# A change to a kernel

A Trainium2 kernel in raw Bass. Each change is traced through the code before it is run; then its result is given, and at the end why.

## The kernel

This version passes the check below. Parts that the changes do not touch are left out, as marked.

~~~python
from contextlib import ExitStack
import concourse.bass as bass
from concourse import mybir
F32 = mybir.dt.float32
BF16 = mybir.dt.bfloat16
I32 = mybir.dt.int32
U32 = mybir.dt.uint32
ALU = mybir.AluOpType
ACT = mybir.ActivationFunctionType
AX = mybir.AxisListType.X
P = 128
EPS = 1e-5
EPS_DEN = 1e-6
RSQRT_MAGIC = float(0x5F3759DF)
def live(index, count):
    return not isinstance(index, int) or 0 <= index < count
def at_least(eng, sem, count):
    if not isinstance(count, int) or count > 0:
        eng.wait_ge(sem, count)
def run_steps(eng, body, first, lo, hi, last, unroll, ring):
    assert (hi - lo) % unroll == 0 and unroll % ring == 0
    for s in range(first, last):
        body(s, s % ring)
def run_quads(eng, body, first, lo, hi, last):
    assert (hi - lo) % 2 == 0
    for q in range(first, last):
        for k in range(4):
            body(q, k, q % 2)
def tiles(first, count=1):
    return bass.ds(first, count) if not isinstance(first, int) else slice(first, first + count)
def flat(ap):
    return ap.rearrange("p a b -> p (a b)")
class Series:
    def __init__(self, eng, sem, base):
        self.eng, self.sem, self.count = eng, sem, base
    def done(self, ins):
        ins.then_inc(self.sem, 1)
        self.count = self.count + 1
    def wait(self):
        at_least(self.eng, self.sem, self.count)
# ... lines 41 to 70 left out
RSTD_STEPS = 13
BIAS_AT = 10
NORMS_IN_STEP = (5, 5, 4)
ALLOC_STEPS = 17
def finish(steps):
    for ins in steps:
        pass
    return ins
def build(nc, x, wq, wk, wv, wo, bq, bk, bv, bo, w_router_t, gate_up, down, w_gate_t, w_up_t, w_down_t, out):
    B, S, D = x.shape
    NH = 16
    HD = D // NH
    E = w_router_t.shape[1]
    F = w_gate_t.shape[1]
    FC = F // P
    NTOK = B * S
    NT = NTOK // P
    TPB = S // P
    ST = (NTOK + E * (P - 1)) // P
    GT = 4
    NG = NT // GT
    QUADS = -(-ST // 4)
    GD = GT * D
    KVW = NH * HD * HD
    CW = D + NH
    assert D == P and TPB == 2 and NT % GT == 0
    RW = 2 * D + 4
    SCALE, SHIFT, TOKEN = 2 * D, 2 * D + 1, 2 * D + 2
    x_dram = x.rearrange("b s d -> (b s) d").rearrange("(t p) d -> p t d", p=P)
    out_rows = out.rearrange("b s d -> (b s) d")
    sorted_rows = nc.dram_tensor("sorted_rows", (ST * P, RW), F32, kind="Internal").ap()
    sorted_tiles = sorted_rows.rearrange("(j p) d -> p j d", p=P)
    cleared_rows = sorted_rows.rearrange("(p j) d -> p j d", p=P)
    with ExitStack() as ctx:
        def sb(name, shape, dt=F32):
            return ctx.enter_context(nc.sbuf_tensor(name, shape, dt))
        def sem(name):
            return ctx.enter_context(nc.semaphore(name))
# ... lines 109 to 111 left out
        ident = sb("ident", [P, P])
        upto = sb("upto", [P, P])
# ... lines 114 to 118 left out
        head_start = sb("head_start", [P, CW])
        in_head = sb("in_head", [P, CW])
        head_mask = sb("head_mask", [P, CW])
# ... lines 122 to 141 left out
        neg = sb("neg", [P, 2, 2 * D])
        ex = sb("ex", [P, 2, 2 * D])
        rl = sb("rl", [P, 2, 2 * D])
        qk = sb("qk", [P, 4, 2 * D])
        vv = sb("vv", [P, 2, CW])
        qT = sb("qT", [P, D])
        carry = sb("carry", [P, CW])
        kv = sb("kv", [P, 4, KVW])
        zq = sb("zq", [P, D])
        den = sb("den", [P, NH])
        rden = sb("rden", [P, NH])
        prod = sb("prod", [P, KVW])
        num = sb("num", [P, D])
        att = sb("att", [P, 2, D])
        attT = sb("attT", [P, D])
        rstd2 = sb("rstd2", [P, 2, GT * (NG + 1)])
# ... lines 158 to 175 left out
        given = sb("given", [P, E])
# ... lines 177 to 197 left out
        nmean3 = sb("nmean3", [P, 2, 4])
        yn = sb("yn", [P, 4, D])
        token_i = sb("token_i", [P, ST], I32)
        pair = [ctx.enter_context(nc.psum_tensor(f"banks{2 * i}", [P, 1024], F32)) for i in range(4)]
        bank = [pair[i // 2][:, 512 * (i % 2):512 * (i % 2 + 1)] for i in range(8)]
        CHUNKS = [(0, 4), (4, 12), (12, NT)]
        s_x = [sem(f"x_loaded{i}") for i in range(len(CHUNKS))]
        s_w = sem("attention_weights_loaded")
# ... lines 206 to 208 left out
        s_iota = sem("indices_written")
        s_const = sem("constants_written")
# ... lines 211 to 225 left out
        s_v = sem("v_ready")
        s_qk = sem("qk_ready")
        s_kv = sem("kv_ready")
        s_z = sem("z_summed")
        s_q_t = sem("q_transposed")
        s_qT = sem("qT_ready")
        s_carried = sem("carry_multiplied")
        s_s = sem("state_summed")
        s_chain = sem("attention_steps")
        s_recip = sem("denominator_inverted")
        s_att = sem("att_ready")
        s_att_t = sem("att_transposed")
# ... lines 238 to 280 left out
        s_fin = sem("output_ready")
        s_fin_last = sem("last_outputs_ready")
        s_out = sem("output_stored")
        CH = 6
        Z_READ, S_READ = [2, 1], [3, 2]
        SN = RSTD_STEPS + 1
        EXTRA, MAINS_FROM = 2, 12
        SQ = RSTD_STEPS + 1
        NORM_STEPS = [4, 3, 2, 1]
        ADDED_BY_POOL = 4 * (QUADS - 2)
        ps_qkv = [bank[0], bank[1]]
        ps_s = [pair[1], pair[2]]
        ps_xT, ps_o = bank[6], bank[7]
        ps_t2, ps_r, ps_y2, ps_rank = bank[6], bank[0], bank[1], bank[7]
        ps_g, ps_u = [bank[2], bank[3]], [bank[4], bank[5]]
# ... lines 296 to 299 left out
        def _(sp):
            for c, (t0, t1) in enumerate(CHUNKS):
                sp.dma_start(rows[:, t0:t1, 0:D], x_dram[:, t0:t1, :]).then_inc(s_x[c], 16)
                if c == 0:
                    for n, w in enumerate((wq, wk, wv)):
                        sp.dma_start(w_qkv[:, n * D:(n + 1) * D], w).then_inc(s_w, 16)
                    sp.dma_start(w_o[:], wo).then_inc(s_w, 16)
            sp.dma_start(w_r[:], w_router_t).then_inc(s_w2, 16)
            sp.dma_start(w_g[:], w_gate_t).then_inc(s_w2, 16)
            sp.dma_start(w_u[:], w_up_t).then_inc(s_w2, 16)
            sp.dma_start(w_d[:], w_down_t.rearrange("(c f) h -> f c h", f=P)).then_inc(s_w2, 16)
            sp.wait_ge(s_zero, 1)
            for j in range(0, ST, ST - NT):
                n = min(ST - NT, ST - j)
                sp.dma_start(cleared_rows[:, j:j + n, :], rows[:, NT:NT + n, :]).then_inc(s_cleared, 16)
            for e in range(0, E, 4):
                sp.dma_start(w_exp[:, e:e + 4, :],
                             gate_up[e:e + 4].rearrange("e h f -> h e f")).then_inc(s_wexp, 16)
                for c in range(FC):
                    sp.dma_start(w_exp_down[:, e:e + 4, c, :],
                                 down[e:e + 4, c * P:(c + 1) * P].rearrange("e f h -> f e h")).then_inc(s_wexp, 16)
            sp.wait_ge(s_scattered, 16 * NT)
            quads = [(q, min(q + 4, ST)) for q in range(0, ST, 4)]
            for n, (j0, j1) in enumerate(quads):
                if n >= 4:
                    sp.wait_ge(s_quad[n % 4], 16 * (n // 4))
                    sp.sem_inc(s_loaded, 1)
                sp.dma_start(rows[:, j0:j1, :], sorted_tiles[:, j0:j1, :]).then_inc(s_quad[n % 4], 16)
            for n in range(len(quads), len(quads) + 4):
                sp.wait_ge(s_quad[n % 4], 16 * (n // 4))
                sp.sem_inc(s_loaded, 1)
        @block.gpsimd
        def _(pool):
            whole = dict(allow_small_or_imprecise_dtypes=True)
            nc.gpsimd.iota(col_index[:], [[1, P]], 0, 0, **whole).then_inc(s_iota, 1)
            nc.gpsimd.iota(row_index[:], [[0, 1]], 0, 1, **whole).then_inc(s_iota, 1)
            nc.gpsimd.iota(row_index_less[:], [[0, 1]], 1 - HD, 1, **whole)
            nc.gpsimd.iota(head_start[:, 0:D].rearrange("p (h d) -> p h d", h=NH), [[HD, NH], [0, HD]], 0, 0, **whole)
            nc.gpsimd.iota(head_start[:, D:CW], [[HD, NH]], 0, 0, **whole).then_inc(s_iota, 1)
            nc.gpsimd.iota(row_start[:], [[0, 1]], 0, P, **whole).then_inc(s_iota, 1)
            nc.gpsimd.memset(rows[:, NT:ST, :], 0.0).then_inc(s_zero, 1)
            nc.gpsimd.iota(rows[:, 0:NT, TOKEN], [[-P, NT]], NTOK, -1, **whole)
            nc.gpsimd.memset(rows[:, 0:NT, TOKEN + 1], 0.0)
            nc.gpsimd.memset(bias_rows[:], 0.0).then_inc(s_bias_clear, 1)
            def step1(t, u):
                pool.wait_ge(s_elu, 2 * (t + 1))
                at_least(pool, s_att, t - 3)
                nc.gpsimd.tensor_tensor(qk[:, u, :], ex[:, u % 2, :], rl[:, u % 2, :], ALU.add).then_inc(s_qk, 1)
                pool.wait_ge(s_qk, t + 1)
                pool.wait_ge(s_v, t + 1)
                at_least(pool, s_s, t - 2)
                k = qk[:, u, D:2 * D].rearrange("p (h o d) -> p h o d", h=NH, o=1).to_broadcast([P, NH, HD, HD])
                v = vv[:, u % 2, 0:D].rearrange("p (h m o) -> p h m o", h=NH, o=1).to_broadcast([P, NH, HD, HD])
                nc.gpsimd.tensor_tensor(kv[:, u, :].rearrange("p (h m d) -> p h m d", h=NH, m=HD),
                                        k, v, ALU.mult).then_inc(s_kv, 1)
            run_steps(pool, step1, 0, 4, 28, NT, 8, 4)
            for g in range(NG):
                u = g % 2
                own = slice(GT * g, GT * (g + 1))
                pool.wait_ge(s_tanh, g + 1)
                nc.gpsimd.tensor_scalar(score[:, u, :], half_tanh[:], 0.5, 0.5,
                                        ALU.mult, ALU.add).then_inc(s_score, 1)
                pool.wait_ge(s_score, g + 1)
                pos = slice(GT * (g + 1), GT * (g + 2))
                nc.gpsimd.tensor_tensor(rows[:, own, SCALE], rstd2[:, 0, pos], score[:, u, :],
                                        ALU.mult).then_inc(s_scale, 1)
                nc.gpsimd.tensor_tensor(rows[:, own, SHIFT], nmean2[:, 0, pos], score[:, u, :],
                                        ALU.mult).then_inc(s_scale, 1)
                pool.wait_ge(s_scale, 2 * g + 2)
                pool.wait_ge(s_sh_out, g + 1)
                pool.wait_ge(s_slot, g + 1)
                if g == 0:
                    pool.wait_ge(s_cleared, 16 * len(range(0, ST, ST - NT)))
                for t in range(GT * g, GT * (g + 1)):
                    nc.gpsimd.indirect_dma_start(
                        out=sorted_rows, out_offset=bass.IndirectOffsetOnAxis(ap=slot_i[:, t:t + 1], axis=0),
                        in_=rows[:, t, :], in_offset=None).then_inc(s_scattered, 16)
            for j in range(ST + 1):
                if j < ADDED_BY_POOL:
                    r = flat(rows[:, j:j + 1, 0:D])
                    pool.wait_ge(s_yn, j + 1)
                    nc.gpsimd.tensor_tensor(r, r, yn[:, j % 4, :], ALU.add).then_inc(s_fin, 1)
                if j > 0:
                    if j <= ADDED_BY_POOL:
                        pool.wait_ge(s_fin, j)
                    else:
                        pool.wait_ge(s_fin_last, j - ADDED_BY_POOL)
                    nc.gpsimd.indirect_dma_start(
                        out=out_rows, out_offset=bass.IndirectOffsetOnAxis(ap=token_i[:, j - 1:j], axis=0),
                        in_=rows[:, j - 1, 0:D], in_offset=None,
                        bounds_check=NTOK - 1, oob_is_err=False).then_inc(s_out, 16)
            pool.wait_ge(s_out, 16 * ST)
        @block.scalar
        def _(act):
            for n, b in enumerate((bq, bk, bv, bo)):
                act.dma_start(bias[:, n * D:(n + 1) * D],
                               b.rearrange("(o d) -> o d", o=1).to_broadcast([P, D])).then_inc(s_bias, 16)
            def bias_row(n):
                if n:
                    act.wait_ge(s_bias_left, n)
                nc.scalar.copy(bias_part[:, n, :], (bias_left if n else bias)[:]).then_inc(s_bias_part, 1)
                act.wait_ge(s_bias_part, n + 1)
                row = slice(32 * n, 32 * n + 1)
                nc.scalar.copy(bias_rows[row, :], bias_part[row, n, :]).then_inc(s_bias_rows, 1)
# ... lines 404 to 407 left out
            def step1(t, u):
                if live(t + 4, NT):
                    at = t + 4
                    act.wait_ge(s_norm1, len(CHUNKS) if not isinstance(t, int) else
                                1 + max(c for c, (t0, _) in enumerate(CHUNKS) if t0 <= at))
                    at_least(act, s_xn_t, t + 3)
                    nc.scalar.activation(xn[:, u % 2, :], flat(rows[:, tiles(at), 0:D]), ACT.Identity,
                                         bias=nm1[:, tiles(at)], scale=rs1[:, tiles(at)]).then_inc(s_xn, 1)
                if live(t + 3, NT):
                    act.wait_ge(s_xn_t, t + 4)
                    at_least(act, s_qkv, t + 2)
                    if u % 2 and live(t, NT):
                        act.wait_ge(s_q_t, t + 1)
                    nc.scalar.copy(xnT[:, (u + 3) % 2, :], ps_xT[:, 0:D]).then_inc(s_xnT, 1)
                if isinstance(t, int) and t == -3:
                    bias_row(2)
                if u % 2 and live(t, NT):
                    act.wait_ge(s_q_t, t + 1)
                    at_least(act, s_carried, t - 1)
                    nc.scalar.copy(qT[:], ps_xT[:, D:2 * D]).then_inc(s_qT, 2)
                if live(t - 2, NT):
                    act.wait_ge(s_att_t, t - 1)
                    at_least(act, s_y, t - 2)
                    nc.scalar.copy(attT[:], ps_o[:, 0:D]).then_inc(s_attT, 1)
                if live(t + 2, NT):
                    act.wait_ge(s_qkv, t + 3)
                    at_least(act, s_qk, t + 1)
                    nc.scalar.activation(neg[:, u % 2, :], ps_qkv[u % 2][:, 0:2 * D], ACT.Relu, scale=-1.0).then_inc(s_neg, 1)
                    nc.scalar.activation(rl[:, u % 2, :], ps_qkv[u % 2][:, 0:2 * D], ACT.Relu).then_inc(s_elu, 1)
                    act.wait_ge(s_neg, t + 3)
                    nc.scalar.activation(ex[:, u % 2, :], neg[:, u % 2, :], ACT.Exp, scale=-1.0).then_inc(s_elu, 1)
                    at_least(act, s_kv, t + 1)
                    nc.scalar.copy(vv[:, u % 2, 0:D], ps_qkv[u % 2][:, 2 * D:3 * D]).then_inc(s_v, 1)
                if live(t - 2, NT):
                    act.wait_ge(s_y, t - 1)
                    nc.scalar.copy(flat(rows[:, tiles(t - 2), D:2 * D]), ps_o[:, D:2 * D]).then_inc(s_y_out, 1)
            def step2(s, u):
                if live(s, NG):
                    for f in range(FC):
                        act.wait_ge(s_gu, 2 * s + 1 + f)
                        at_least(act, s_h, 2 * s - 1 + f)
                        nc.scalar.activation(silu_g[:, f, :], ps_g[f][:], ACT.Silu).then_inc(s_silu, 1)
                if live(s + 1, NG):
                    act.wait_ge(s_xm_t, s + 2)
                    at_least(act, s_logit, s)
                    nc.scalar.copy(xmT[:, (u + 1) % 2, :], ps_t2[:]).then_inc(s_xmT, 1)
                if live(s + 3, NG):
                    act.wait_ge(s_norm2, s + 4)
                    for k in range(GT):
                        c = tiles(GT * (s + 3) + k)
                        ins = nc.scalar.activation(
                            ya[:, (u + 1) % 2, k * D:(k + 1) * D], flat(rows[:, c, D:2 * D]),
                            ACT.Identity, bias=nmean2[:, 1, c], scale=rstd2[:, 1, c])
                        if k % 2:
                            ins.then_inc(s_ya, 1)
                if live(s + 2, NG):
                    act.wait_ge(s_norm2, s + 4)
                    at_least(act, s_xm_t, s + 1)
                    for k in range(GT):
                        c = tiles(GT * (s + 3) + k)
                        ins = nc.scalar.activation(
                            xm[:, u % 2, k * D:(k + 1) * D], flat(rows[:, tiles(GT * (s + 2) + k), 0:D]),
                            ACT.Identity, bias=nmean2[:, 0, c], scale=rstd2[:, 0, c])
                    ins.then_inc(s_xm, 1)
                if live(s, NG):
                    act.wait_ge(s_top, s + 1)
                    at_least(act, s_score, s)
                    nc.scalar.activation(half_tanh[:], top[:, u, :], ACT.Tanh, scale=0.5).then_inc(s_tanh, 1)
                    act.wait_ge(s_sh, s + 1)
                    nc.scalar.copy(rows[:, tiles(GT * s, GT), D:2 * D],
                                   ps_y2[:].rearrange("p (t d) -> p t d", d=D)).then_inc(s_sh_out, 1)
# ... lines 479 to 511 left out
        def _(dve):
# ... lines 513 to 515 left out
            def stats_of(t0, t1):
                for t in range(t0, t1):
                    yield nc.vector.bn_stats(stats[:, t, :], rows[:, t, 0:D])
            def norm_chunk(c, series):
                r = slice(*CHUNKS[c])
                return rstd_steps(nc, series, [stats[:, r, n] for n in range(6)], D,
                                  [scratch1[:, n, r] for n in range(4)], rs1[:, r], nm1[:, r])
# ... lines 523 to 543 left out
            def left_of_bias(n):
                dve.wait_ge(s_bias_part, n + 1)
                if n:
                    dve.wait_ge(s_bias_left, n)
                nc.vector.tensor_tensor(bias_left[:], (bias_left if n else bias)[:], bias_part[:, n, :],
                                        ALU.subtract).then_inc(s_bias_left, 1)
# ... lines 550 to 567 left out
            def first_step1(t, u):
                if isinstance(t, int) and t <= 2:
                    step1(t, u, norms_of_last_chunk(t), 1)
                else:
                    step1(t, u)
            def norms_of_last_chunk(t):
                for n in range(NORMS_IN_STEP[t]):
                    ins = next(last_norms)
                    if t == 2 and n == NORMS_IN_STEP[t] - 1:
                        ins.then_inc(s_norm1, 1)
                    yield ins
            def step1(t, u, others=iter(()), between=3):
                def other(count=between):
                    for _ in range(count):
                        next(others, None)
                multiplied = S_READ[u % 2]
                if live(t, NT):
                    dve.wait_ge(s_z, t + 1)
                    nc.vector.tensor_tensor(zq[:], ps_qkv[u % 2][:, 3 * D:4 * D], qk[:, u, 0:D],
                                            ALU.mult).then_inc(s_chain, 1)
                    other()
                if u % 2 == 0 and live(t, NT):
                    nc.vector.tensor_tensor(carry[:], ps_qkv[0][:, 0:CW], head_mask[:], ALU.mult).then_inc(s_chain, 1)
                    other()
                if live(t - 1, NT):
                    dve.wait_ge(s_chain, CH * (t - 1) + S_READ[1 - u % 2] + 3)
                    nc.vector.reciprocal(rden[:], rden[:]).then_inc(s_recip, 1)
                    other()
                if live(t, NT):
                    dve.wait_ge(s_s, t + 1)
                    nc.vector.tensor_tensor(
                        prod[:].rearrange("p (h m d) -> p h m d", h=NH, m=HD),
                        ps_s[u % 2][:].rearrange("p (h m d) -> p h m d", h=NH, m=HD),
                        qk[:, u, 0:D].rearrange("p (h o d) -> p h o d", h=NH, o=1).to_broadcast([P, NH, HD, HD]),
                        ALU.mult).then_inc(s_chain, 1)
                    other()
                if live(t - 1, NT):
                    dve.wait_ge(s_recip, t)
                    dve.wait_ge(s_chain, CH * t)
                    at_least(dve, s_att_t, t - 2)
                    nc.vector.tensor_tensor(att[:, 1 - u % 2, :].rearrange("p (h m) -> p h m", h=NH),
                                            num[:].rearrange("p (h m) -> p h m", h=NH),
                                            rden[:].rearrange("p (h o) -> p h o", o=1).to_broadcast([P, NH, HD]),
                                            ALU.mult).then_inc(s_att, 1)
                    other()
                if live(t, NT):
                    dve.wait_ge(s_chain, CH * t + Z_READ[u % 2])
                    nc.vector.tensor_reduce(den[:], zq[:].rearrange("p (h d) -> p h d", h=NH), AX,
                                            ALU.add).then_inc(s_chain, 1)
                    other()
                    dve.wait_ge(s_chain, CH * t + multiplied)
                    at_least(dve, s_att, t)
                    nc.vector.tensor_reduce(num[:], prod[:].rearrange("p (n d) -> p n d", d=HD), AX,
                                            ALU.add).then_inc(s_chain, 1)
                    other()
                    dve.wait_ge(s_chain, CH * t + multiplied + 1)
                    if u % 2 == 0:
                        nc.vector.tensor_scalar(rden[:], den[:], EPS_DEN, None, ALU.add).then_inc(s_chain, 1)
                        other()
                    else:
                        dve.wait_ge(s_carried, t + 1)
                        nc.vector.scalar_tensor_tensor(out=rden[:], in0=den[:], scalar=EPS_DEN,
                                                       in1=ps_xT[:, 3 * D:2 * D + CW],
                                                       op0=ALU.add, op1=ALU.add).then_inc(s_chain, 1)
                        other()
                        dve.wait_ge(s_chain, CH * t + multiplied + 2)
                        nc.vector.tensor_tensor(num[:], num[:], ps_xT[:, 2 * D:3 * D], ALU.add).then_inc(s_chain, 1)
                        other()
                other(99)
            def slot_steps(g, u):
                dve.wait_ge(s_rank, g + 1)
                last, now = 1 - u, u
                sr = Series(dve, s_alloc, ALLOC_STEPS * g)
                tensor, scalar, fused = nc.vector.tensor_tensor, nc.vector.tensor_scalar, nc.vector.scalar_tensor_tensor
                def wide(ap):
                    return ap.rearrange("p (o e) -> p o e", o=1).to_broadcast([P, GT, E])
                ranks = ps_rank[:, 0:GT * E].rearrange("p (t e) -> p t e", e=E)
                totals = ps_rank[:, GT * E:(GT + 1) * E]
                yield sr.done(tensor(taken[:, now, :], taken[:, last, :], totals, ALU.add))
                yield sr.done(tensor(room_left[:], room[:, last, :], taken[:, last, :], ALU.subtract))
                yield sr.done(tensor(shift_taken[:], shift[:, last, :], taken[:, last, :], ALU.add))
                sr.wait()
                yield sr.done(fused(out=need[:], in0=taken[:, now, :], scalar=float(P - 1), in1=room[:, last, :],
                                    op0=ALU.add, op1=ALU.subtract))
                yield sr.done(tensor(in_new[:], ranks, wide(room_left[:]), ALU.is_ge))
                yield sr.done(tensor(slot_of[:], ranks, wide(shift_taken[:]), ALU.add))
                sr.wait()
                yield sr.done(scalar(need[:], need[:], 7, 7, ALU.logical_shift_right, ALU.logical_shift_left))
                sr.wait()
                yield sr.done(nc.vector.tensor_tensor_scan(given[:], ones[:, 0:E], need[:], 0.0, ALU.mult, ALU.add))
                yield sr.done(tensor(room[:, now, :], room[:, last, :], need[:], ALU.add))
                sr.wait()
                ends = flat(all_ends[:, tiles(g + 1), :])
                yield sr.done(scalar(ends, given[:], flat(all_ends[:, tiles(g), E - 1:E]), None, ALU.add))
                sr.wait()
                yield sr.done(tensor(shift_new[:], ends, room[:, now, :], ALU.subtract))
                sr.wait()
                yield sr.done(tensor(shift_gain[:], shift_new[:], shift[:, last, :], ALU.subtract))
                sr.wait()
                yield sr.done(tensor(in_new[:], in_new[:], wide(shift_gain[:]), ALU.mult))
                yield sr.done(fused(out=moved[:], in0=need[:], scalar=0.0, in1=shift_gain[:],
                                    op0=ALU.is_gt, op1=ALU.mult))
                sr.wait()
                yield sr.done(tensor(slot_of[:], slot_of[:], in_new[:], ALU.add))
                yield tensor(shift[:, now, :], shift[:, last, :], moved[:], ALU.add)
                sr.wait()
                yield sr.done(tensor(slot_of[:], slot_of[:], chosen[:, now, :, :], ALU.mult))
                sr.wait()
                yield sr.done(nc.vector.tensor_reduce(slot[:], slot_of[:], AX, ALU.add))
                sr.wait()
                yield nc.vector.tensor_copy(slot_i[:, tiles(GT * g, GT)], slot[:]).then_inc(s_slot, 1)
            def h_and_choice_steps(s, u):
                logits = ps_r[:, 0:GT * E].rearrange("p (k e) -> p k e", e=E)
                def h(f):
                    dve.wait_ge(s_silu, 2 * s + 1 + f)
                    at_least(dve, s_sh, s)
                    return nc.vector.tensor_tensor(hT[:, f, :], silu_g[:, f, :], ps_u[f][:], ALU.mult).then_inc(s_h, 1)
# ... lines 685 to 743 left out
            def step2(s, u):
                slots = slot_steps(s - 1, 1 - u) if live(s - 1, NG) else iter(())
                mains = h_and_choice_steps(s, u) if live(s, NG) else iter(())
                for n, ins in enumerate(prepare_steps(s, u)):
                    for _ in range(EXTRA if n == GT - 1 else 1):
                        next(slots, None)
                    if n >= MAINS_FROM and (n - MAINS_FROM) % 2 == 0:
                        next(mains, None)
                for ins in slots:
                    pass
                for ins in mains:
                    pass
# ... lines 756 to 774 left out
                def norm_step(count=1):
                    for _ in range(count):
                        next(norms3["steps"], None)
# ... lines 778 to 817 left out
            def norm_quad(q, n, norm, parity):
                dve.wait_ge(s_stats3, min(4 * q, ST) if isinstance(q, int) else 4 * q)
                for ins in rstd_steps(nc, norm, [stats3[:, 0:n, k] for k in range(6)], D,
                                      [scratch3[:, k, 0:n] for k in range(4)], rstd3[:, parity, 0:n],
                                      nmean3[:, parity, 0:n]):
                    last = ins
                    yield ins
                norm.done(last)
                c = tiles(4 * (q - 1), n)
                yield nc.vector.tensor_scalar(token_i[:, c], rows[:, c, TOKEN], -1.0, float(NTOK),
                                              ALU.mult, ALU.add)
            run_quads(dve, step3, -1, 3, 11, QUADS + 2)
        @block.tensor
        def _(pe):
            def step1(t, u):
                odd = u % 2
                if live(t, NT):
                    pe.wait_ge(s_qk, t + 1)
                    pe.wait_ge(s_v, t + 1)
                    if isinstance(t, int) and t == 0:
                        pe.wait_ge(s_const, 4)
                    ins = nc.tensor.matmul(ps_qkv[u % 2][:, 3 * D:4 * D], upto[:], qk[:, u, D:2 * D],
                                           start=True, stop=True)
                    if not odd:
                        ins = nc.tensor.matmul(ps_qkv[0][:, 0:CW], qk[:, u, D:2 * D], vv[:, 0, :],
                                               start=True, stop=True)
                    ins.then_inc(s_z, 1)
                    pe.wait_ge(s_kv, t + 1)
                    at_least(pe, s_chain, CH * (t - 2) + S_READ[odd])
                    for half in range(2):
                        cols = slice(half * 512, (half + 1) * 512)
                        ins = nc.tensor.matmul(ps_s[u % 2][:, cols], upto[:], kv[:, u, cols], start=True, stop=True)
                    ins.then_inc(s_s, 1)
                if not odd and live(t - 1, NT):
                    pe.wait_ge(s_chain, CH * t)
                if live(t + 3, NT):
                    pe.wait_ge(s_xn, t + 4)
                    at_least(pe, s_xnT, t + 3)
                    nc.tensor.transpose(ps_xT[:, 0:D], xn[:, (u + 3) % 2, :], ident[:]).then_inc(s_xn_t, 1)
                if odd and live(t, NT):
                    nc.tensor.transpose(ps_xT[:, D:2 * D], qk[:, u, 0:D], ident[:]).then_inc(s_q_t, 2)
                if live(t - 2, NT):
                    pe.wait_ge(s_att, t - 1)
                    at_least(pe, s_y_out, t - 2)
                    nc.tensor.transpose(ps_o[:, 0:D], att[:, u % 2, :], ident[:]).then_inc(s_att_t, 1)
                if live(t + 2, NT):
                    pe.wait_ge(s_xnT, t + 3)
                    if isinstance(t, int) and t == -2:
                        pe.wait_ge(s_const, 2)
                        pe.wait_ge(s_bias_rows, 3)
                        pe.wait_ge(s_w, 64)
                    at_least(pe, s_chain, CH * t + Z_READ[odd])
                    nc.tensor.matmul(ps_qkv[u % 2][:, 0:3 * D], ones_bf[:], bias_rows[:, 0:3 * D],
                                     start=True, stop=False)
                    nc.tensor.matmul(ps_qkv[u % 2][:, 0:3 * D], xnT[:, u % 2, :], w_qkv[:],
                                     start=False, stop=True).then_inc(s_qkv, 1)
                if live(t - 2, NT):
                    pe.wait_ge(s_attT, t - 1)
                    nc.tensor.matmul(ps_o[:, D:2 * D], ones_bf[:], bias_rows[:, 3 * D:4 * D],
                                     start=True, stop=False)
                    nc.tensor.matmul(ps_o[:, D:2 * D], attT[:], w_o[:], start=False, stop=True).then_inc(s_y, 1)
                if odd and live(t, NT):
                    pe.wait_ge(s_qT, t + 1)
                    pe.wait_ge(s_chain, CH * (t - 1) + Z_READ[0])
                    nc.tensor.matmul(ps_xT[:, 2 * D:2 * D + CW], qT[:], carry[:], start=True, stop=True
                                     ).then_inc(s_carried, 2)
            pe.wait_ge(s_const, 1)
            run_steps(pe, step1, -3, 4, 28, NT + 2, 8, 4)
            def step2(s, u):
                def gate_up_of(f):
                    if live(s, NG):
                        at_least(pe, s_h, 2 * s - 1 + f)
                        nc.tensor.matmul(ps_g[f][:], w_g[:, f * P:(f + 1) * P], xmT[:, u % 2, :],
                                         start=True, stop=True)
                        nc.tensor.matmul(ps_u[f][:], w_u[:, f * P:(f + 1) * P], xmT[:, u % 2, :],
                                         start=True, stop=True).then_inc(s_gu, 1)
                if live(s, NG):
                    pe.wait_ge(s_xmT, s + 1)
                gate_up_of(0)
                if live(s, NG):
                    at_least(pe, s_chosen, s)
                    for k in range(GT):
                        ins = nc.tensor.matmul(ps_r[:, k * E:(k + 1) * E], xmT[:, u % 2, k * P:(k + 1) * P],
                                               w_r[:], start=True, stop=True)
                    ins.then_inc(s_logit, 1)
                gate_up_of(1)
                if live(s + 1, NG):
                    pe.wait_ge(s_xm, s + 2)
                    at_least(pe, s_xmT, s + 1)
                    for k in range(GT):
                        ins = nc.tensor.transpose(ps_t2[:, k * P:(k + 1) * P],
                                                  xm[:, (u + 1) % 2, k * D:(k + 1) * D], ident[:])
                    ins.then_inc(s_xm_t, 1)
                def rank():
                    n = GT * E
                    pick = chosen[:, u, :, :].rearrange("p k e -> p (k e)")
                    pe.wait_ge(s_chosen, s + 1)
                    nc.tensor.matmul(ps_rank[:, 0:n], before_bf[:], pick, start=True, stop=False)
                    for k in range(1, GT):
                        nc.tensor.matmul(ps_rank[:, k * E:n], ones_bf[:], pick[:, 0:n - k * E],
                                         start=False, stop=k == GT - 1)
                    for k in range(GT):
                        ins = nc.tensor.matmul(ps_rank[:, n:n + E], ones_bf[:], pick[:, k * E:(k + 1) * E],
                                               start=k == 0, stop=k == GT - 1)
                    ins.then_inc(s_rank, 1)
                if isinstance(s, int) and s == NG - 1:
                    rank()
                if live(s, NG):
                    pe.wait_ge(s_h, 2 * s + 2)
                    at_least(pe, s_sh_out, s)
                    for k in range(GT):
                        for f in range(FC):
                            ins = nc.tensor.matmul(ps_y2[:, k * D:(k + 1) * D], hT[:, f, k * P:(k + 1) * P],
                                                   w_d[:, f, :], start=f == 0, stop=f == FC - 1)
                    ins.then_inc(s_sh, 1)
                if live(s, NG) and not (isinstance(s, int) and s == NG - 1):
                    rank()
            pe.wait_ge(s_w2, 64)
            pe.wait_ge(s_const, 7)
            pe.wait_ge(s_xnT, NT)
            pe.wait_ge(s_chain, CH * NT)
            step2(-1, 1)
            pe.wait_ge(s_chain, CH * NT)
            pe.wait_ge(s_y_out, NT)
            run_steps(pe, step2, 0, 1, 7, NG, 2, 2)
            pe.wait_ge(s_tile_rank, 1)
            nc.tensor.matmul(ps_turn[0:1, 0:P], tile_rank[:], ident[:], start=True, stop=True).then_inc(s_tile_row, 1)
            def step3(q, u, parity):
                j = 4 * q + u
                if live(j, ST):
                    e = pe.value_load(tile_expert[0:1, tiles(j)], min_val=0, max_val=E - 1)
                if live(j + 3, ST):
                    pe.wait_ge(s_xs, j + 4)
                    at_least(pe, s_xsT, j + 3)
                    nc.tensor.transpose(ps_xs[:, 0:D], xs[:, (u + 1) % 2, :], ident[:]).then_inc(s_xs_t, 1)
                if live(j + 2, ST):
                    pe.wait_ge(s_xsT, j + 3)
# ... lines 955 to 972 left out
_INS = ["x", "wq", "wk", "wv", "wo", "bq", "bk", "bv", "bo", "w_router_t", "gate_up", "down",
        "w_gate_t", "w_up_t", "w_down_t"]
def kernel(**inputs):
    import numpy as np
    import concourse.bacc as bacc
    from concourse.bass_utils import run_bass_kernel_spmd
    given = {n: np.asarray(a) for n, a in inputs.items()}
    laid = {
        "x": given["L0_attn_x"],
        "wq": given["L0_attn_Wq"], "wk": given["L0_attn_Wk"], "wv": given["L0_attn_Wv"], "wo": given["L0_attn_Wo"],
        "bq": given["L0_attn_bq"], "bk": given["L0_attn_bk"], "bv": given["L0_attn_bv"], "bo": given["L0_attn_bo"],
        "w_router_t": given["L0_ffn_w_router"].T, "gate_up": given["L0_ffn_gate_up_proj"],
        "down": given["L0_ffn_down_proj"], "w_gate_t": given["L0_ffn_w_gate"].T,
        "w_up_t": given["L0_ffn_w_up"].T, "w_down_t": given["L0_ffn_w_down"].T,
# ... lines 987 to 989 left out
    for name in _INS:
        a = np.ascontiguousarray(laid[name])
        arrays[f"in_{name}"] = a
        args.append(nc.dram_tensor(f"in_{name}", a.shape, mybir.dt.from_np(a.dtype), kind="ExternalInput").ap())
    out = nc.dram_tensor("out_0", laid["x"].shape, F32, kind="ExternalOutput").ap()
# ... lines 995 to 998 left out
~~~

## The check

Each version is built for the chip and then run in the instruction-level simulator with its race detector on. The run must end, and the outputs must be finite and agree with the reference within bounds. A version can fail by a data race, a semaphore race, a deadlock, NaN or inf, wrong values, a read of memory that it has not written, or a refusal by the build. The simulator fills memory that was never written with NaN and refuses most reads of bytes that still belong to an earlier tile.

## Change 1, to the kernel above

~~~diff
--- before.py
+++ after.py
@@ -142,16 +142,14 @@
         neg = sb("neg", [P, 2, 2 * D])
         ex = sb("ex", [P, 2, 2 * D])
         rl = sb("rl", [P, 2, 2 * D])
-        qk = sb("qk", [P, 4, 2 * D])
         vv = sb("vv", [P, 2, CW])
         qT = sb("qT", [P, D])
         carry = sb("carry", [P, CW])
-        kv = sb("kv", [P, 4, KVW])
-        zq = sb("zq", [P, D])
+        kvq = sb("kvq", [P, 4, KVW + 2 * D])
         den = sb("den", [P, NH])
         rden = sb("rden", [P, NH])
-        prod = sb("prod", [P, KVW])
-        num = sb("num", [P, D])
+        prod = sb("prod", [P, KVW + D])
+        sums = sb("sums", [P, 2, CW])
         att = sb("att", [P, 2, D])
         attT = sb("attT", [P, D])
         rstd2 = sb("rstd2", [P, 2, GT * (NG + 1)])
@@ -198,8 +196,10 @@
         nmean3 = sb("nmean3", [P, 2, 4])
         yn = sb("yn", [P, 4, D])
         token_i = sb("token_i", [P, ST], I32)
-        pair = [ctx.enter_context(nc.psum_tensor(f"banks{2 * i}", [P, 1024], F32)) for i in range(4)]
-        bank = [pair[i // 2][:, 512 * (i % 2):512 * (i % 2 + 1)] for i in range(8)]
+        trio = [ctx.enter_context(nc.psum_tensor(f"banks{3 * i}", [P, 1536], F32)) for i in range(2)]
+        last_two = ctx.enter_context(nc.psum_tensor("banks6", [P, 1024], F32))
+        bank = [trio[i // 3][:, 512 * (i % 3):512 * (i % 3 + 1)] for i in range(6)]
+        bank += [last_two[:, 0:512], last_two[:, 512:1024]]
         CHUNKS = [(0, 4), (4, 12), (12, NT)]
         s_x = [sem(f"x_loaded{i}") for i in range(len(CHUNKS))]
         s_w = sem("attention_weights_loaded")
@@ -231,7 +231,11 @@
         s_qT = sem("qT_ready")
         s_carried = sem("carry_multiplied")
         s_s = sem("state_summed")
-        s_chain = sem("attention_steps")
+        s_carry = sem("state_masked")
+        s_prod = sem("state_times_q")
+        s_sums = sem("head_sums_ready")
+        s_added = sem("carried_added")
+        s_den = sem("denominator_ready")
         s_recip = sem("denominator_inverted")
         s_att = sem("att_ready")
         s_att_t = sem("att_transposed")
@@ -281,15 +285,14 @@
         s_fin = sem("output_ready")
         s_fin_last = sem("last_outputs_ready")
         s_out = sem("output_stored")
-        CH = 6
-        Z_READ, S_READ = [2, 1], [3, 2]
+        Z0, K0, Q0 = KVW, KVW, KVW + D
         SN = RSTD_STEPS + 1
         EXTRA, MAINS_FROM = 2, 12
         SQ = RSTD_STEPS + 1
         NORM_STEPS = [4, 3, 2, 1]
         ADDED_BY_POOL = 4 * (QUADS - 2)
-        ps_qkv = [bank[0], bank[1]]
-        ps_s = [pair[1], pair[2]]
+        ps_s = [trio[0][:, 0:KVW + D], trio[1][:, 0:KVW + D]]
+        ps_qkv = [trio[0][:, KVW + D:KVW + 4 * D], trio[1][:, KVW + D:KVW + 4 * D]]
         ps_xT, ps_o = bank[6], bank[7]
         ps_t2, ps_r, ps_y2, ps_rank = bank[6], bank[0], bank[1], bank[7]
         ps_g, ps_u = [bank[2], bank[3]], [bank[4], bank[5]]
@@ -301,7 +304,7 @@
             for c, (t0, t1) in enumerate(CHUNKS):
                 sp.dma_start(rows[:, t0:t1, 0:D], x_dram[:, t0:t1, :]).then_inc(s_x[c], 16)
                 if c == 0:
-                    for n, w in enumerate((wq, wk, wv)):
+                    for n, w in enumerate((wk, wq, wv)):
                         sp.dma_start(w_qkv[:, n * D:(n + 1) * D], w).then_inc(s_w, 16)
                     sp.dma_start(w_o[:], wo).then_inc(s_w, 16)
             sp.dma_start(w_r[:], w_router_t).then_inc(s_w2, 16)
@@ -334,8 +337,8 @@
             nc.gpsimd.iota(col_index[:], [[1, P]], 0, 0, **whole).then_inc(s_iota, 1)
             nc.gpsimd.iota(row_index[:], [[0, 1]], 0, 1, **whole).then_inc(s_iota, 1)
             nc.gpsimd.iota(row_index_less[:], [[0, 1]], 1 - HD, 1, **whole)
-            nc.gpsimd.iota(head_start[:, 0:D].rearrange("p (h d) -> p h d", h=NH), [[HD, NH], [0, HD]], 0, 0, **whole)
-            nc.gpsimd.iota(head_start[:, D:CW], [[HD, NH]], 0, 0, **whole).then_inc(s_iota, 1)
+            nc.gpsimd.iota(head_start[:].rearrange("p (m h) -> p m h", h=NH), [[0, HD + 1], [HD, NH]], 0, 0,
+                           **whole).then_inc(s_iota, 1)
             nc.gpsimd.iota(row_start[:], [[0, 1]], 0, P, **whole).then_inc(s_iota, 1)
             nc.gpsimd.memset(rows[:, NT:ST, :], 0.0).then_inc(s_zero, 1)
             nc.gpsimd.iota(rows[:, 0:NT, TOKEN], [[-P, NT]], NTOK, -1, **whole)
@@ -344,13 +347,14 @@
             def step1(t, u):
                 pool.wait_ge(s_elu, 2 * (t + 1))
                 at_least(pool, s_att, t - 3)
-                nc.gpsimd.tensor_tensor(qk[:, u, :], ex[:, u % 2, :], rl[:, u % 2, :], ALU.add).then_inc(s_qk, 1)
+                nc.gpsimd.tensor_tensor(kvq[:, u, K0:K0 + 2 * D], ex[:, u % 2, :], rl[:, u % 2, :],
+                                        ALU.add).then_inc(s_qk, 1)
                 pool.wait_ge(s_qk, t + 1)
                 pool.wait_ge(s_v, t + 1)
-                at_least(pool, s_s, t - 2)
-                k = qk[:, u, D:2 * D].rearrange("p (h o d) -> p h o d", h=NH, o=1).to_broadcast([P, NH, HD, HD])
-                v = vv[:, u % 2, 0:D].rearrange("p (h m o) -> p h m o", h=NH, o=1).to_broadcast([P, NH, HD, HD])
-                nc.gpsimd.tensor_tensor(kv[:, u, :].rearrange("p (h m d) -> p h m d", h=NH, m=HD),
+                at_least(pool, s_s, t - 3)
+                k = kvq[:, u, K0:K0 + D].rearrange("p (o h d) -> p o h d", h=NH, o=1).to_broadcast([P, HD, NH, HD])
+                v = vv[:, u % 2, 0:D].rearrange("p (m h o) -> p m h o", h=NH, o=1).to_broadcast([P, HD, NH, HD])
+                nc.gpsimd.tensor_tensor(kvq[:, u, 0:KVW].rearrange("p (m h d) -> p m h d", h=NH, m=HD),
                                         k, v, ALU.mult).then_inc(s_kv, 1)
             run_steps(pool, step1, 0, 4, 28, NT, 8, 4)
             for g in range(NG):
@@ -391,7 +395,7 @@
             pool.wait_ge(s_out, 16 * ST)
         @block.scalar
         def _(act):
-            for n, b in enumerate((bq, bk, bv, bo)):
+            for n, b in enumerate((bk, bq, bv, bo)):
                 act.dma_start(bias[:, n * D:(n + 1) * D],
                                b.rearrange("(o d) -> o d", o=1).to_broadcast([P, D])).then_inc(s_bias, 16)
             def bias_row(n):
@@ -423,7 +427,7 @@
                     bias_row(2)
                 if u % 2 and live(t, NT):
                     act.wait_ge(s_q_t, t + 1)
-                    at_least(act, s_carried, t - 1)
+                    at_least(act, s_carried, t // 2)
                     nc.scalar.copy(qT[:], ps_xT[:, D:2 * D]).then_inc(s_qT, 2)
                 if live(t - 2, NT):
                     act.wait_ge(s_att_t, t - 1)
@@ -580,59 +584,44 @@
                 def other(count=between):
                     for _ in range(count):
                         next(others, None)
-                multiplied = S_READ[u % 2]
-                if live(t, NT):
-                    dve.wait_ge(s_z, t + 1)
-                    nc.vector.tensor_tensor(zq[:], ps_qkv[u % 2][:, 3 * D:4 * D], qk[:, u, 0:D],
-                                            ALU.mult).then_inc(s_chain, 1)
-                    other()
                 if u % 2 == 0 and live(t, NT):
-                    nc.vector.tensor_tensor(carry[:], ps_qkv[0][:, 0:CW], head_mask[:], ALU.mult).then_inc(s_chain, 1)
+                    dve.wait_ge(s_z, t // 2 + 1)
+                    nc.vector.tensor_tensor(carry[:], ps_qkv[0][:, 0:CW], head_mask[:], ALU.mult).then_inc(s_carry, 1)
                     other()
                 if live(t - 1, NT):
-                    dve.wait_ge(s_chain, CH * (t - 1) + S_READ[1 - u % 2] + 3)
-                    nc.vector.reciprocal(rden[:], rden[:]).then_inc(s_recip, 1)
+                    dve.wait_ge(s_den, t)
+                    nc.vector.reciprocal(rden[:], den[:]).then_inc(s_recip, 1)
                     other()
                 if live(t, NT):
                     dve.wait_ge(s_s, t + 1)
                     nc.vector.tensor_tensor(
-                        prod[:].rearrange("p (h m d) -> p h m d", h=NH, m=HD),
-                        ps_s[u % 2][:].rearrange("p (h m d) -> p h m d", h=NH, m=HD),
-                        qk[:, u, 0:D].rearrange("p (h o d) -> p h o d", h=NH, o=1).to_broadcast([P, NH, HD, HD]),
-                        ALU.mult).then_inc(s_chain, 1)
+                        prod[:].rearrange("p (m c) -> p m c", c=D),
+                        ps_s[u % 2].rearrange("p (m c) -> p m c", c=D),
+                        kvq[:, u, Q0:Q0 + D].rearrange("p (o c) -> p o c", o=1).to_broadcast([P, HD + 1, D]),
+                        ALU.mult).then_inc(s_prod, 1)
                     other()
                 if live(t - 1, NT):
                     dve.wait_ge(s_recip, t)
-                    dve.wait_ge(s_chain, CH * t)
                     at_least(dve, s_att_t, t - 2)
-                    nc.vector.tensor_tensor(att[:, 1 - u % 2, :].rearrange("p (h m) -> p h m", h=NH),
-                                            num[:].rearrange("p (h m) -> p h m", h=NH),
-                                            rden[:].rearrange("p (h o) -> p h o", o=1).to_broadcast([P, NH, HD]),
+                    nc.vector.tensor_tensor(att[:, 1 - u % 2, :].rearrange("p (m h) -> p m h", h=NH),
+                                            sums[:, 1 - u % 2, 0:D].rearrange("p (m h) -> p m h", h=NH),
+                                            rden[:].rearrange("p (o h) -> p o h", o=1).to_broadcast([P, HD, NH]),
                                             ALU.mult).then_inc(s_att, 1)
                     other()
                 if live(t, NT):
-                    dve.wait_ge(s_chain, CH * t + Z_READ[u % 2])
-                    nc.vector.tensor_reduce(den[:], zq[:].rearrange("p (h d) -> p h d", h=NH), AX,
-                                            ALU.add).then_inc(s_chain, 1)
+                    dve.wait_ge(s_prod, t + 1)
+                    nc.vector.tensor_reduce(sums[:, u % 2, :], prod[:].rearrange("p (n d) -> p n d", d=HD), AX,
+                                            ALU.add).then_inc(s_sums, 1)
                     other()
-                    dve.wait_ge(s_chain, CH * t + multiplied)
-                    at_least(dve, s_att, t)
-                    nc.vector.tensor_reduce(num[:], prod[:].rearrange("p (n d) -> p n d", d=HD), AX,
-                                            ALU.add).then_inc(s_chain, 1)
+                    dve.wait_ge(s_sums, t + 1)
+                    if u % 2:
+                        dve.wait_ge(s_carried, t // 2 + 1)
+                        nc.vector.tensor_tensor(sums[:, 1, :], sums[:, 1, :], ps_xT[:, 2 * D:2 * D + CW],
+                                                ALU.add).then_inc(s_added, 1)
+                        other()
+                        dve.wait_ge(s_added, t // 2 + 1)
+                    nc.vector.tensor_scalar(den[:], sums[:, u % 2, D:CW], EPS_DEN, None, ALU.add).then_inc(s_den, 1)
                     other()
-                    dve.wait_ge(s_chain, CH * t + multiplied + 1)
-                    if u % 2 == 0:
-                        nc.vector.tensor_scalar(rden[:], den[:], EPS_DEN, None, ALU.add).then_inc(s_chain, 1)
-                        other()
-                    else:
-                        dve.wait_ge(s_carried, t + 1)
-                        nc.vector.scalar_tensor_tensor(out=rden[:], in0=den[:], scalar=EPS_DEN,
-                                                       in1=ps_xT[:, 3 * D:2 * D + CW],
-                                                       op0=ALU.add, op1=ALU.add).then_inc(s_chain, 1)
-                        other()
-                        dve.wait_ge(s_chain, CH * t + multiplied + 2)
-                        nc.vector.tensor_tensor(num[:], num[:], ps_xT[:, 2 * D:3 * D], ALU.add).then_inc(s_chain, 1)
-                        other()
                 other(99)
             def slot_steps(g, u):
                 dve.wait_ge(s_rank, g + 1)
@@ -834,28 +823,26 @@
                 if live(t, NT):
                     pe.wait_ge(s_qk, t + 1)
                     pe.wait_ge(s_v, t + 1)
-                    if isinstance(t, int) and t == 0:
+                    if t == 0:
                         pe.wait_ge(s_const, 4)
-                    ins = nc.tensor.matmul(ps_qkv[u % 2][:, 3 * D:4 * D], upto[:], qk[:, u, D:2 * D],
-                                           start=True, stop=True)
+                    nc.tensor.matmul(ps_s[u % 2][:, Z0:Z0 + D], upto[:], kvq[:, u, K0:K0 + D], start=True, stop=True)
                     if not odd:
-                        ins = nc.tensor.matmul(ps_qkv[0][:, 0:CW], qk[:, u, D:2 * D], vv[:, 0, :],
-                                               start=True, stop=True)
-                    ins.then_inc(s_z, 1)
+                        nc.tensor.matmul(ps_qkv[0][:, 0:CW], kvq[:, u, K0:K0 + D], vv[:, 0, :],
+                                         start=True, stop=True).then_inc(s_z, 1)
                     pe.wait_ge(s_kv, t + 1)
-                    at_least(pe, s_chain, CH * (t - 2) + S_READ[odd])
+                    at_least(pe, s_prod, t - 1)
                     for half in range(2):
                         cols = slice(half * 512, (half + 1) * 512)
-                        ins = nc.tensor.matmul(ps_s[u % 2][:, cols], upto[:], kv[:, u, cols], start=True, stop=True)
+                        ins = nc.tensor.matmul(ps_s[u % 2][:, cols], upto[:], kvq[:, u, cols], start=True, stop=True)
                     ins.then_inc(s_s, 1)
                 if not odd and live(t - 1, NT):
-                    pe.wait_ge(s_chain, CH * t)
+                    pe.wait_ge(s_added, t // 2)
                 if live(t + 3, NT):
                     pe.wait_ge(s_xn, t + 4)
                     at_least(pe, s_xnT, t + 3)
                     nc.tensor.transpose(ps_xT[:, 0:D], xn[:, (u + 3) % 2, :], ident[:]).then_inc(s_xn_t, 1)
                 if odd and live(t, NT):
-                    nc.tensor.transpose(ps_xT[:, D:2 * D], qk[:, u, 0:D], ident[:]).then_inc(s_q_t, 2)
+                    nc.tensor.transpose(ps_xT[:, D:2 * D], kvq[:, u, Q0:Q0 + D], ident[:]).then_inc(s_q_t, 2)
                 if live(t - 2, NT):
                     pe.wait_ge(s_att, t - 1)
                     at_least(pe, s_y_out, t - 2)
@@ -866,7 +853,7 @@
                         pe.wait_ge(s_const, 2)
                         pe.wait_ge(s_bias_rows, 3)
                         pe.wait_ge(s_w, 64)
-                    at_least(pe, s_chain, CH * t + Z_READ[odd])
+                    at_least(pe, s_prod, t + 1)
                     nc.tensor.matmul(ps_qkv[u % 2][:, 0:3 * D], ones_bf[:], bias_rows[:, 0:3 * D],
                                      start=True, stop=False)
                     nc.tensor.matmul(ps_qkv[u % 2][:, 0:3 * D], xnT[:, u % 2, :], w_qkv[:],
@@ -878,9 +865,9 @@
                     nc.tensor.matmul(ps_o[:, D:2 * D], attT[:], w_o[:], start=False, stop=True).then_inc(s_y, 1)
                 if odd and live(t, NT):
                     pe.wait_ge(s_qT, t + 1)
-                    pe.wait_ge(s_chain, CH * (t - 1) + Z_READ[0])
+                    pe.wait_ge(s_carry, t // 2 + 1)
                     nc.tensor.matmul(ps_xT[:, 2 * D:2 * D + CW], qT[:], carry[:], start=True, stop=True
-                                     ).then_inc(s_carried, 2)
+                                     ).then_inc(s_carried, 1)
             pe.wait_ge(s_const, 1)
             run_steps(pe, step1, -3, 4, 28, NT + 2, 8, 4)
             def step2(s, u):
@@ -935,9 +922,9 @@
             pe.wait_ge(s_w2, 64)
             pe.wait_ge(s_const, 7)
             pe.wait_ge(s_xnT, NT)
-            pe.wait_ge(s_chain, CH * NT)
+            pe.wait_ge(s_added, NT // 2)
             step2(-1, 1)
-            pe.wait_ge(s_chain, CH * NT)
+            pe.wait_ge(s_prod, NT)
             pe.wait_ge(s_y_out, NT)
             run_steps(pe, step2, 0, 1, 7, NG, 2, 2)
             pe.wait_ge(s_tile_rank, 1)
@@ -977,10 +964,13 @@
     import concourse.bacc as bacc
     from concourse.bass_utils import run_bass_kernel_spmd
     given = {n: np.asarray(a) for n, a in inputs.items()}
+    NH, HD = 16, 8
+    def by_place(a):
+        return a.reshape(a.shape[:-1] + (NH, HD)).swapaxes(-1, -2).reshape(a.shape)
     laid = {
         "x": given["L0_attn_x"],
-        "wq": given["L0_attn_Wq"], "wk": given["L0_attn_Wk"], "wv": given["L0_attn_Wv"], "wo": given["L0_attn_Wo"],
-        "bq": given["L0_attn_bq"], "bk": given["L0_attn_bk"], "bv": given["L0_attn_bv"], "bo": given["L0_attn_bo"],
+        "wq": given["L0_attn_Wq"], "wk": given["L0_attn_Wk"], "wv": by_place(given["L0_attn_Wv"]), "wo": by_place(given["L0_attn_Wo"].T).T,
+        "bq": given["L0_attn_bq"], "bk": given["L0_attn_bk"], "bv": by_place(given["L0_attn_bv"]), "bo": given["L0_attn_bo"],
         "w_router_t": given["L0_ffn_w_router"].T, "gate_up": given["L0_ffn_gate_up_proj"],
         "down": given["L0_ffn_down_proj"], "w_gate_t": given["L0_ffn_w_gate"].T,
         "w_up_t": given["L0_ffn_w_up"].T, "w_down_t": given["L0_ffn_w_down"].T,
~~~

### Trace

1. Hunks in order.
 - SBUF: `qk`, `kv`, `zq`, `num` go. `kvq` [P,4,1280], `prod` [P,1152] and `sums` [P,2,144] come (KVW = 16·8·8 = 1024, CW = 144).
 - PSUM: four pairs become two trios (banks 0-2, 3-5) plus `last_two` (6-7).
 - Semaphores: `s_chain` becomes `s_carry`, `s_prod`, `s_sums`, `s_added`, `s_den`.
 - Views: `ps_s` is columns 0:1152 of a trio, `ps_qkv` columns 1152:1536.
 - Weights and biases load in order k, q, v.
 - `head_start` is one iota in (m h) order.
 - Pool writes `kvq`, and its wait becomes `at_least(pool, s_s, t - 3)`.
 - ACT waits `s_carried, t // 2`.
 - The DVE attention chain and the PE matmuls and waits are rewritten.
 - The host permutes Wv, bv and Wo.

2. Space. PSUM takes 6 + 6 + 4 = 16 KiB, exactly the 8 banks. SBUF loses 1024+4096+128+1024+128 = 6400 floats per partition and gains 5120+1152+288 = 6560, so it grows by 640 bytes. Z lies at 1024:1152 and qkv at 1152:1536, both inside the trio's third bank, and each matmul output stays in one bank.

3. Layout. Does each product still match its head? The projection gives k then q, so `kvq[:, u, K0:K0 + 2 * D]` puts K at 1024 and Q at 1152 = Q0. The kv product is (m h d): k is broadcast over m, and v is read as (m h). `by_place` turns h·8+m into m·16+h in Wv columns, bv and Wo rows. `prod` has 9 blocks of 128: eight m blocks and the Z block. Reducing groups of 8 gives 144 sums at m·16+h, so columns 128:144 hold the 16 denominators. The layout agrees throughout.

4. Carry. `head_start[:].rearrange("p (m h) -> p m h", h=NH)` with `[[0, HD + 1], [HD, NH]]` gives 8h in all nine blocks, which suits (m h) columns and the 16 trailing ones. The single iota keeps its one `s_iota` increment. The mask is computed in `constant_steps`, partly left out; its operands keep their shape. The first carry still follows `s_z`, raised by PE after its `s_const` wait of 4. Numbers agree: `qT` times the masked carry gives all 144 columns, added to `sums[:, 1, :]` on odd tiles.

5. Operands. `prod` reads 1152 PSUM floats over three banks in one DVE instruction. The Trainium skill's advanced-details page says one instruction can read several PSUM banks on trn2. Its other operand, Q, is SBUF. The odd addition has one SBUF and one PSUM input. Pool reads only SBUF. The k, v and Q broadcasts are [P,8,16,8] and [P,9,128], matching their outputs.

6. The third bank is now shared. Can PE write Z(t) while DVE still reads Z(t-2)? The Z matmul comes before `at_least(pe, s_prod, t - 1)` in its step, which looks suspicious. At PE step t-2, however, the qkv matmul for tile t waits `at_least(pe, s_prod, t + 1)` with that step's t, that is count t-1. For t=2 this is `s_prod` >= 1 at step 0; for t=31, 30 at step 29. PE is therefore past prod(t-2) before Z(t). Closed by that earlier wait.

7. Can ACT read qkv(t) while PE writes Z(t) or the carry product? PE waits `s_qk, t + 1` and `s_v, t + 1`. The v copy is ACT's last read of that bank, after neg and rl on a FIFO engine. In the other direction, qkv(t+2) is written only after prod(t), and ACT reads it after `s_qkv, t + 3`. DVE next reads that bank after `s_z` or `s_s`, both behind `s_v`. No ACT/DVE overlap remains.

8. The carry read at even t uses `ps_qkv[0]`, overwritten by qkv(t+2) after `s_prod` t+1. prod(t) follows the carry read in DVE's strict FIFO, and the Vector page of the Trainium skill says the next op starts only after the earlier pipe drains. The warning there is about read-after-write freshness, not this overwrite.
   The bits: Z and carry use `start=True` singly, while the qkv bias/weight pair is adjacent on PE, so no foreign `start` falls inside the accumulation.

9. DVE read-after-write, for which FIFO is insufficient. prod to sums: `s_prod, t + 1`. sums to addition or den: `s_sums, t + 1`. Addition to den: `s_added, t // 2 + 1`. den to reciprocal: `s_den, t` next step. reciprocal to att: `s_recip, t`. For tile 0 the counts are 1, 1, none, 1, 1; for tile 1 they are 2, 2, 1, 2, 2; for tile 31, 32, 32, 16, 32, 32. att(t-1) reads `sums` behind this chain.

10. DVE overwrites. `sums` slot t%2 was last read by att(t-2) at step t-1. The wait on prod(t), issued after that att, precedes the new write. `den` is rewritten after the wait on `s_recip`. `rden` is rewritten after `s_den` of tile t, whose op follows att(t-1). `prod` is rewritten after the previous `s_sums` wait. `carry` is rewritten after `s_carried` of the preceding odd step. All covered.

11. Pool slots. `kvq` slot t%4 is reused at t. `s_att` >= t-3 means att(t-4) finished, hence prod(t-4), hence `s_s`(t-4) and the PE reads before it. On odd tiles it also implies `s_carried`, later than the q transpose. The relaxed `s_s` count t-3 covers exactly tiles through t-4, the previous user. For t=4 both waits are 1. `vv` slot 0 is overwritten by v(t+2) after `s_qkv` t+3, behind the carry matmul on PE.

12. Bank 6. Odd t=1: the carried count goes to 1, DVE adds, `s_added` = 1. PE step 2 waits `s_added, 1` before transposing into `ps_xT`. Step 32 waits 16. For odd t=3, ACT waits `s_carried` >= 1 before overwriting `qT`, and PE waits `s_carry` >= 2. Increments of 1 fit all `t // 2` forms.

13. Deadlock. PE's qkv(t+2) needs prod(t), which needs `s_s`(t) earlier in the same PE step. DVE before prod(t) needs den(t-1) and, for odd t-1, the carried product ending PE step t-1. That needs `qT`, copied by ACT before its wait on qkv(t+1). att(t-1), after prod(t), needs only the transpose of tile t-3 at PE step t-1. No cycle. Removing DVE operations leaves fewer `other()` calls, but `other(99)` drains the norms.

14. Phase change. Before step2(-1), bank 6 is free at `s_added` 16. Before banks 0-5 are reused, `s_prod` = NT proves every DVE read there finished; ACT's last v copy precedes the last `s_s`. `s_y_out` frees bank 7. Users of the old names inside `step3` and other omitted lines cannot be judged.

15. Forecast: a pass. The riskiest access is the Z matmul into the bank shared with qkv, placed ahead of its visible `s_prod` wait. It is closed two steps earlier by `at_least(pe, s_prod, t + 1)`. No race, layout or count fault was found; residual risk is in omitted lines.

Verdict before the run: it passes the check (chance of passing: 85 in 100).

### Result

The version passed the check. It also gave the right result on a Trainium2 chip.

## Why change 1 passed

A near version failed with a data race:

~~~text
PsumBankConflict: PSUM bank conflict (core 0): PE WRITE(banks0) and the earlier Activation READ(banks0) both use PSUM bank 2, partitions 0-31, and nothing orders them: the earlier instruction is Activation instruction #19 and engine PE is only synchronized with Activation instructions through #18.
Prior Instruction I-809 : ACT TensorCopy out=[dt.float32@vv_set:[[288, 128], [1, 128]]] in=[dt.float32@banks0_set+1408:[[1536, 128], [1, 128]]]  update:S[v_ready]++1
[cut]
~~~

From that version to this one:

~~~diff
--- before.py
+++ after.py
@@ -823,9 +823,9 @@
                 if live(t, NT):
                     pe.wait_ge(s_qk, t + 1)
+                    pe.wait_ge(s_v, t + 1)
                     if t == 0:
                         pe.wait_ge(s_const, 4)
                     nc.tensor.matmul(ps_s[u % 2][:, Z0:Z0 + D], upto[:], kvq[:, u, K0:K0 + D], start=True, stop=True)
                     if not odd:
-                        pe.wait_ge(s_v, t + 1)
                         nc.tensor.matmul(ps_qkv[0][:, 0:CW], kvq[:, u, K0:K0 + D], vv[:, 0, :],
                                          start=True, stop=True).then_inc(s_z, 1)
~~~

The easiest place to break is the Z matmul into `ps_s[u % 2][:, Z0:Z0 + D]`. Z is columns 1024:1152 of a trio. ACT's v copy reads columns 1408:1536. The bytes are disjoint, but both lie in columns 1024:1536, one PSUM bank. The PSUM page of the Trainium skill decides the case: two engines must be kept apart by bank and quadrant, not by address.

`pe.wait_ge(s_v, t + 1)`, printed before that matmul, orders it after the v copy, which is ACT's last read of that tile's qkv. `pe.wait_ge(s_qk, t + 1)` cannot do this: through Pool's `s_elu` wait it reaches only the exp, which ACT issues before the v copy.

The near version kept the `s_v` wait only inside `if not odd`, after the Z matmul. Its message names the ACT read at `banks0_set+1408`, updating `v_ready`, in bank 2, with PE synchronized only through #18 while the copy is #19. The PE writer's line is cut, but on `banks0` the Z matmul is the only PE write that stands between the two places of the `s_v` wait. The kernel before the change also put Z beside qkv in one bank, and there too the `s_v` wait came first. The near version on a chip: not run.

The trace in hindsight. The forecast was right. Step 7 decided it: it quotes `s_v, t + 1` and the v copy as ACT's last read of the shared bank. Step 6 closes the other neighbour, DVE's read of the bank in prod(t-2); its counts, 1 for t=2 and 30 for t=31, recompute.

Step 8 is false in "the next op starts only after the earlier pipe drains": the Vector page adds "A next op that is not held starts earlier". The overwrite it covers rests on strict FIFO order on DVE.

Tile 31 and the count 16 assume NT = 32, a size not printed. Step 4's mask and step 14's `step3` rest on omitted lines; the name `constant_steps` in step 4 stands nowhere in the printed code. The pass leaves no fault there in the simulated run.

To carry over. When a matmul output is placed in a PSUM bank that another engine still reads, check that the wait for that engine's last read of the bank stands before the matmul, even where the columns are disjoint.
